# A change to a kernel

A Trainium2 kernel in raw Bass. Each change is traced through the code before it is run; then its result is given, and at the end why.

## The inputs

The reference program's inputs, by name, type and shape:

~~~text
L0_attn_y_all: float32 [4, 2048, 256]
L0_attn_Wq: float32 [64, 256]
L0_attn_bq: float32 [64]
L0_attn_Wk: float32 [64, 256]
L0_attn_bk: float32 [64]
L0_attn_Wv: float32 [64, 256]
L0_attn_bv: float32 [64]
L0_attn_Wo: float32 [256, 64]
L0_attn_bo: float32 [256]
L0_ffn_weight: float32 [256, 256]
L0_ffn_bias: float32 [256]
L1_attn_W_Q: float32 [256, 256]
L1_attn_W_K: float32 [256, 256]
L1_attn_W_V: float32 [256, 256]
L1_attn_W_O: float32 [256, 256]
L1_ffn_W_r: float32 [256, 256]
L1_ffn_W_k: float32 [256, 256]
L1_ffn_W_v: float32 [256, 256]
L1_ffn_mu_r: float32 [256]
L1_ffn_mu_k: float32 [256]
~~~

## The kernel

This version passes the check below. Parts that the changes do not touch are left out, as marked.

~~~python
from contextlib import ExitStack
import numpy as np
import concourse.bass as bass
from concourse import mybir
ALU = mybir.AluOpType
ACT = mybir.ActivationFunctionType
AX = mybir.AxisListType
F32 = mybir.dt.float32
F16 = mybir.dt.float16
BF16 = mybir.dt.bfloat16
I32 = mybir.dt.int32
FP8 = mybir.dt.float8e4
P = 128
B, T, D = 4, 2048, 256
NT = T // P
CH = 512
NQ = T // CH
TPC = CH // P
DC = D // P
EPS = 1e-5
NEG = -1e38
HALF = 64
DK0 = 64
H, DK1 = 16, 16
HG = 4
NHG = H // HG
VW = DK1 + 1
STORED = ((0, 0, 1), (0, 1, 0))
PARTS = 2
PROWS = len(STORED[0]) * DK1
LIFT = 4.0
PSTEPS = 4
UNIT1 = 32768.0
REST = 2 * DK1
MAXROWS = 2
RROWS = REST + MAXROWS
KRING, QRING = 6, 4
STEPS = [(q, kbs) for q in range(NQ) for kbs in [*[(kb,) for kb in range(TPC * q + 1)],
                                                 (TPC * q + 1, TPC * q + 3), (TPC * q + 2,)]]
STEP_AT = {(q, kb): n for n, (q, kbs) in enumerate(STEPS) for kb in kbs}
NSTEP = len(STEPS)
PAIRS0 = [(q, kp) for q in range(NQ) for kp in range(TPC * (q + 1) // 2)]
PAIR_AT = {s: n for n, s in enumerate(PAIRS0)}
CHUNKS = [(b, q) for b in range(B) for q in range(NQ)]
def span(q, kb):
    return max(0, kb - TPC * q) * P
def width(i, c):
    return CH if c < i // TPC else (i % TPC + 1) * P
def chunk_no(b, q):
    return NQ * b + q
def before(b, q, back=1):
    n = chunk_no(b, q) - back
    return CHUNKS[n] if n >= 0 else None
def lane(b, q):
    return q % 2 if b == 0 else 0
def shared(b, q):
    if b == 0:
        return before(b, q, 2) if q >= 2 else None
    return (0, NQ - 2) if (b, q) == (1, 0) else before(b, q)
def parts_slot(b, bl):
    return bl if b == 0 else bl % 2
def parts_before(b, q, bl):
    if b == 0:
        return (0, q - 1, bl) if q else None
    if bl >= 2:
        return (b, q, bl - 2)
    pb, pq = before(b, q)
    return (pb, pq, bl if pb == 0 else bl + 2)
def block_no(b, hg, q):
    return NHG * NQ * b + NQ * hg + q
def block_before(b, hg, q, back):
    n = block_no(b, hg, q) - back
    if n < 0:
        return None
    bb, rest = divmod(n, NHG * NQ)
    return (bb, *divmod(rest, NQ))
def step_no(b, hg, k):
    return (b * NHG + hg) * NSTEP + k
def step_before(b, hg, k, back):
    n = step_no(b, hg, k) - back
    if n < 0:
        return None
    g, kk = divmod(n, NSTEP)
    return (g // NHG, g % NHG, kk)
def first_step(q):
    return STEP_AT[q, 0]
def final_step(q):
    return STEP_AT[q, TPC * q + 2]
def score_jobs(k):
    q, kbs = STEPS[k]
    if kbs[0] == TPC * q + 2:
        half = CH - span(q, kbs[0])
        return [[(pair, kbs[0], half * pair, half) for pair in range(HG // 2)]]
    jobs = []
    for pair in range(HG // 2):
        pieces, at = [], 0
        for kb in kbs:
# ... lines 98 to 101 left out
def scored_with(b, hg, c):
    return [("scores", (b, hg, k, j)) for k in sorted({STEP_AT[NQ - 1, kb] for kb in range(TPC * c, TPC * (c + 1))})
            for j in range(len(score_jobs(k)))]
def scored_for(b, hg, q):
    return [("scores", (b, hg, k, j)) for k in range(STEP_AT[q, TPC * q], final_step(q) + 1)
            for j in range(len(score_jobs(k)))]
def max_units(b, hg, q):
    return [(b, hg, i, c, g) for i in range(TPC * q, TPC * (q + 1)) for c in range(q + 1) for g in range(HG // 2)
            if c < q or i % TPC in (0, 3) or (i % TPC == 1 and g == 0)]
def max_pieces(i, c, g):
    if c == i // TPC and i % TPC == 0:
        return [(g, i, 0, P), (g, i + 2, P, 3 * P)]
    if c == i // TPC and i % TPC == 1:
        return [(pair, i, 2 * P * pair, 2 * P) for pair in range(HG // 2)]
    return [(g, i, 0, width(i, c))]
BATCH = 600.0
UNIT = BATCH / 40
LEAD = 85.0
PACE0, AHEAD0 = 150.0, 50.0
PACE1, AHEAD1 = 150.0, -110.0
HOP = 0.25
SWITCH = {("F", "R"): 0.31, ("F", "C"): 0.31, ("R", "F"): 0.15, ("R", "C"): 0.15, ("C", "F"): 0.14, ("C", "R"): 0.14,
          ("F", "H"): 0.31, ("R", "H"): 0.15, ("C", "H"): 0.14, ("H", "C"): 0.14, ("H", "F"): 0.14, ("H", "R"): 0.14}
STICK = 100.0
PATIENCE = 0.25
STRETCH, WAYS, MOVE = 25.0, 16, 10.0
HOMES = {"D": (0, 2, 4), "E": (0, 1, 2, 3, 4, 5, 6), "P": (6, 5, 4, 3, 2, 1, 0), "O": (6,), "V": (7,)}
FAR_M, FAR_S = 2, 2
scored, paired = [], []
class State:
    def __init__(self, left, listed, jobs):
        self.left = left
        self.ready = {e: [] for e in ("PE", "DVE", "ACT", "POOL", "SP")}
        for name in listed:
            if not left[name]:
                self.ready[jobs[name][0]].append(name)
        self.ready_at = dict.fromkeys(listed, 0.0)
        self.free_at = dict.fromkeys(self.ready, 0.0)
        self.order = {e: [] for e in self.ready}
        self.vacant = [0.0] * 8
        self.home, self.tenants, self.start = {}, {}, {}
        self.now, self.mode, self.todo, self.work = 0.0, None, len(listed), 0.0
    def copy(self):
        new = State({}, (), {})
        new.now, new.mode, new.todo, new.work = self.now, self.mode, self.todo, self.work
        new.left, new.ready_at, new.free_at = dict(self.left), dict(self.ready_at), dict(self.free_at)
        new.home, new.start, new.vacant = dict(self.home), dict(self.start), list(self.vacant)
        new.ready = {e: list(names) for e, names in self.ready.items()}
        new.order = {e: list(names) for e, names in self.order.items()}
        new.tenants = {n: list(names) for n, names in self.tenants.items()}
        return new
class Order:
    def __init__(self):
        self.jobs = {}
        self.listed = []
    def add(self, eng, kind, item, key, time, *after, lat=0.0, claim=None, free=None, mode=None):
        name = (kind, item)
        assert name not in self.jobs, name
        self.jobs[name] = (eng, key, time, lat, [a for a in after if a is not None and a[1] is not None],
                           claim, free, mode)
        self.listed.append(name)
    def run(self):
        jobs = self.jobs
        for name, (_, _, _, _, after, _, free, _) in jobs.items():
# ... lines 166 to 192 left out
    def weights(self, at, way):
        kinds = sorted({name[0] for name in self.listed if self.jobs[name][0] == "PE"})
        if way == 0:
            return {}
        by = np.random.RandomState(WAYS * at + way).uniform(-MOVE, MOVE, len(kinds))
        return dict(zip(kinds, by))
# ... lines 199 to 202 left out
        now, mode, todo = state.now, state.mode, state.todo
        def possible(name):
            at, claim = ready_at[name], jobs[name][5]
            if claim == "D":
                return max(at, min(max(vacant[n], vacant[n + 1]) for n in HOMES[claim]))
            return max(at, sorted(vacant[n] for n in HOMES[claim])[claim == "E"]) if claim else at
# ... lines 209 to 275 left out
        state.now, state.mode, state.todo = now, mode, todo
def chunk_jobs(o, b, q):
    at = [BATCH * (b - 1) + PACE0 * q + AHEAD0]
    def key(step=1.0):
        at[0] += step
        return at[0]
    c = (b, q)
    p, p2, same = before(b, q), before(b, q, 2), shared(b, q)
    add = o.add
    def norm(ln, *after):
        add("DVE", "stats", (ln, *c), key(), 1.75, *after, ("norm", same and (ln, *same)), ("root", same and (ln, *same)))
        add("POOL", "root", (ln, *c), key(), 1.33, ("stats", (ln, *c)), ("norm", same and (ln, *same)))
        old = (2, *same) if ln == 0 and same else (ln - 1, *c) if ln else None
        add("DVE", "norm", (ln, *c), key(), 1.3, ("root", (ln, *c)),
            ("turn", old))
    def turn(ln, *after):
        add("PE", "turn", (ln, *c), key(), 0.87, ("norm", (ln, *c)), lat=0.1, claim="D", mode="F")
        add("ACT", "turned", (ln, *c), key(), 1.05, ("turn", (ln, *c)), *after, free=("turn", (ln, *c)))
    def both(ln):
        return (("turned", (ln, *c)),)
# ... lines 296 to 330 left out
        old = divmod(n - 2, len(PAIRS0)) if n >= 2 else None
        old = old and (old[0], *PAIRS0[old[1]])
# ... lines 333 to 358 left out
    norm(2, ("addf", (*c, 0)), ("addf", (*c, 1)))
    add("SP", "store x2", c, key(), 0.1, ("addf", (*c, 0)), ("addf", (*c, 1)), lat=3.0)
    turn(2, ("QK0", c), ("V0", c))
    for t in range(TPC):
        n = TPC * chunk_no(b, q) + t - 2
        old = (*CHUNKS[n // TPC], n % TPC) if n >= 0 else None
# ... lines 365 to 368 left out
    for bl in range(4):
        there = parts_before(b, q, bl)
        add("PE", "RT", (*c, bl), key(), 0.43, ("RT", p and (*p, bl)), *[("roped", (*c, t)) for t in range(TPC)], ("put", there), lat=0.1,
            claim="P", mode="F")
        add("ACT", "hi", (*c, bl), key(0.3), 0.49, ("RT", (*c, bl)), ("put", there))
        add("DVE", "res", (*c, bl), key(0.3), 0.61, ("hi", (*c, bl)), free=("RT", (*c, bl)))
        add("SP", "put", (*c, bl), key(0.9), 0.5, ("res", (*c, bl)), lat=4.0)
    for n in range(2):
        add("PE", "V1", (*c, n), key(), 1.71, *both(2), lat=0.1, claim="P", mode="F")
        add("ACT", "v1", (*c, n), key(), 0.5, ("V1", (*c, n)), ("put v", p), free=("V1", (*c, n)))
    add("SP", "put v", c, key(), 0.4, ("v1", (*c, 0)), ("v1", (*c, 1)), lat=4.0)
def head_jobs(o, b, hg):
    add = o.add
    for q in range(NQ):
        pos = BATCH * b + UNIT * (10 * hg + q * (q + 1) // 2)
        me = (b, hg, q)
        slot = block_before(b, hg, q, KRING)
        add("SP", "load k", me, pos - LEAD - 25, 0.15, ("put", (b, q, 2 * (hg // 2) + 1)),
            *(scored_with(*slot) if slot else []), lat=4.5)
        slot = block_before(b, hg, q, QRING)
        add("SP", "load q", me, pos - LEAD - 25, 0.15, ("put", (b, q, 2 * (hg // 2))),
            *(scored_for(*slot) if slot else []), lat=4.5)
        slot = block_before(b, hg, q, 2 * NQ)
        add("SP", "load v", me, pos - 25, 0.1, ("put v", (b, q)),
            *([("values", n[:3]) for _, n in scored_with(*slot) if n[3] == 0] if slot else []), lat=4.0)
        old = block_before(b, hg, q, 1)
        units = max_units(b, hg, q)
        for n, unit in enumerate(units):
# ... lines 397 to 402 left out
            far = paired[-1 - FAR_M] if len(paired) > FAR_M else None
            add("PE", "max", unit, key, 0.215 * size + (0.09 * len(pieces) if c == q else 0), ("load q", me),
                ("load k", (b, hg, c)), ("max d", far and (*far, 1)), lat=0.1, claim="E", mode="R")
            for odd in range(2):
                add("DVE", "max d", (*unit, odd), key, 0.07 * reads + 0.533 * size, ("max", unit),
                    ("nmax", block_before(b, hg, q, 2)), free=(("max", unit), odd))
        end = pos - LEAD + UNIT * (q + 1)
        add("DVE", "nmax", me, end, 0.8, *[("max d", (*unit, odd)) for unit in units for odd in range(2)], ("turnmax", old))
        add("PE", "turnmax", me, end - 20, 0.07, ("nmax", me), lat=0.1, claim="P", mode="C")
        add("DVE", "turnmax d", me, end - 20, 0.13, ("turnmax", me), ("rows", block_before(b, hg, q, 2)),
            free=("turnmax", me))
        add("SP", "rows", me, end - 20, 0.3, ("turnmax d", me), lat=2.6)
        for k in range(first_step(q), final_step(q) + 1):
            kbs = STEPS[k][1]
            key = pos + UNIT * kbs[0] / TPC
            diagonal = kbs[0] >= TPC * q
            two = step_before(b, hg, k, PSTEPS)
            exps = []
            for j, pieces in enumerate(score_jobs(k)):
                size = sum(cols for *_, cols in pieces) / CH
                scored.append((b, hg, k, j))
                far = scored[-1 - FAR_S] if len(scored) > FAR_S else None
                add("PE", "scores", (b, hg, k, j), key + j, 0.215 * size + (0.09 * len(pieces) if diagonal else 0),
                    ("rows", me), *[("load k", (b, hg, c)) for c in sorted({kb // TPC for kb in kbs})],
                    ("exp", far and (*far, 1)), lat=0.1, claim="E", mode="R")
                for odd in range(2):
                    exps.append(("exp", (b, hg, k, j, odd)))
                    add("ACT", *exps[-1], key + j + odd / 2, 0.05 + 0.427 * size,
                        ("scores", (b, hg, k, j)), ("values", two), lat=0.1, free=(("scores", (b, hg, k, j)), odd))
            size = sum(CH - span(q, kb) for kb in kbs) / CH
            add("PE", "values", (b, hg, k), key + 5, 0.84 * size, *exps,
                ("load v", (b, hg, kbs[0] // TPC)), ("values", (b, hg, k - 1) if kbs[0] else None), lat=0.1,
                claim="V" if kbs[0] == 0 else None, mode="C")
        end = pos + UNIT * (q + 1)
        add("ACT", "copy out", me, end - 20, 0.49, ("values", (b, hg, final_step(q))),
            ("turnout", block_before(b, hg, q, 2)), free=("values", (b, hg, first_step(q))))
        add("PE", "turnout", me, end + 2, 0.43, ("copy out", me), lat=0.1, claim="P", mode="F")
        add("DVE", "out", me, end + 2, 0.63, ("turnout", me), ("put att", block_before(b, hg, q, 2)),
            free=("turnout", me))
        add("SP", "put att", me, end + 2, 0.1, ("out", me), lat=3.0)
def tail_jobs(o, b, q):
    at = [BATCH * (b + 1) + PACE1 * q + AHEAD1]
    def key(step=1.0):
        at[0] += step
        return at[0]
    c = (b, q)
    p, p2 = before(b, q), before(b, q, 2)
    add = o.add
    lent = (0, NQ - 1) if c == (0, 0) else None
    add("SP", "load x2", c, key(), 0.1, ("store x2", c), ("store y", p2),
        *[("put", (0, NQ - 1, bl)) for bl in (2, 3) if c in ((0, 0), (0, 1))], lat=4.0)
    add("SP", "load att", c, key(), 0.1, *[("put att", (b, hg, q)) for hg in range(NHG)],
        ("turn", p and ("A", *p)), lat=4.0)
    def turn(ln, source, *after):
        add("PE", "turn", (ln, *c), key(), 0.87, source, lat=0.1, claim="D", mode="F")
        add("ACT", "turned", (ln, *c), key(), 1.05, ("turn", (ln, *c)), *after, free=("turn", (ln, *c)))
    def both(ln):
        return (("turned", (ln, *c)),)
    turn("A", ("load att", c), *[("V", p and (*p, n)) for n in range(2)],
         *[("QK1", lent and (*lent, t)) for t in range(TPC)], *[("V1", lent and (*lent, n)) for n in range(2)])
    for n in range(2):
        add("PE", "WO1", (*c, n), key(), 1.71, *both("A"), lat=0.1, claim="P", mode="F")
        add("DVE", "add1", (*c, n), key(), 0.62, ("WO1", (*c, n)), ("load x2", c), free=("WO1", (*c, n)))
    add("DVE", "stats", (3, *c), key(), 1.75, ("add1", (*c, 0)), ("add1", (*c, 1)), ("norm", p and (3, *p)),
        ("root", p and (3, *p)))
    add("POOL", "root", (3, *c), key(), 1.33, ("stats", (3, *c)), ("norm", p and (3, *p)))
    add("DVE", "norm", (3, *c), key(), 1.3, ("root", (3, *c)), ("turn", p and (3, *p)), ("turn", lent and (2, *lent)))
    add("POOL", "carry", c, key(), 0.2, *[("mix", p and (*p, i)) for i in range(2)],
        *[("prod", p and (*p, i)) for i in range(2)])
    turn(3, ("norm", (3, *c)), ("carry", c))
    for i in (1, 0):
        add("ACT", "prod", (*c, i), key(), 1.2, *both(3), ("carry", c),
            *[(("R", "K")[i], p and (*p, n)) for n in range(2)], *[("RT", lent and (*lent, bl)) for bl in range(4)])
        add("DVE", "mix", (*c, i), key(), 1.33, ("prod", (*c, i)), *both(3))
    for n in range(2):
        add("PE", "K", (*c, n), key(), 1.71, ("mix", (*c, 1)), lat=0.1, claim="P", mode="F")
        add("ACT", "relu", (*c, n), key(), 0.5, ("K", (*c, n)), *[("WO1", (*c, m)) for m in range(2)],
            free=("K", (*c, n)))
        add("POOL", "sq", (*c, n), key(), 1.04, ("relu", (*c, n)))
    for n in range(2):
        add("PE", "R", (*c, n), key(), 1.71, ("mix", (*c, 0)), lat=0.1, claim="P", mode="F")
        add("ACT", "gate", (*c, n), key(), 0.5, ("R", (*c, n)), ("addv", p and (*p, n)),
            lent and (("FFN", lent) if n else ("scores0", (*lent, TPC * NQ // 2 - 1))), free=("R", (*c, n)))
    for n in range(2):
        add("PE", "V", (*c, n), key(), 1.71, ("sq", (*c, 0)), ("sq", (*c, 1)), lat=0.1, claim="P", mode="F")
        add("DVE", "gated", (*c, n), key(), 0.6, ("V", (*c, n)), ("gate", (*c, n)), free=("V", (*c, n)))
        add("POOL", "addv", (*c, n), key(), 1.24, ("gated", (*c, n)))
    add("SP", "store y", c, key(), 0.1, ("addv", (*c, 0)), ("addv", (*c, 1)), lat=3.0)
def schedule():
    o = Order()
    for b, q in CHUNKS:
        chunk_jobs(o, b, q)
    for b in range(B):
        for hg in range(NHG):
            head_jobs(o, b, hg)
    for b, q in CHUNKS:
        tail_jobs(o, b, q)
    return o, o.run()
PLAN, ORDER = schedule()
COUNT, _seen = {}, {}
for _eng in ("PE", "DVE", "ACT", "POOL", "SP"):
    for _kind, _item in ORDER[_eng]:
        _seen[_kind] = _seen.get(_kind, 0) + 1
        COUNT[_kind, _item] = _seen[_kind]
KINDS = [k for k in _seen if k not in ("load x", "store x2", "put", "put v", "load k", "load q", "load v", "rows",
                                       "rows0", "put att", "load att", "load x2", "store y")]
FREED_BY = {"turn": "turned", "V0": "v0", "max0": "max0 d", "turnmax0": "turnmax0 d", "wtotal": "wbase", "scores0": "exp0", "FFN": "ffn",
            "QK1": "rope", "RT": "res", "V1": "v1", "max": "max d", "turnmax": "turnmax d", "scores": "exp",
            "turnout": "out", "WO1": "add1", "R": "gate", "K": "relu", "V": "gated"}
TENANT_BEFORE = {}
# ... lines 513 to 515 left out
REPEAT, FILL, LEAST, FIRST = 0.23, 0.8, 0.7, 14
def repeats():
    out, done, mode = {}, 0.0, None
# ... lines 519 to 531 left out
        mode = md
    return out
VACATED = {n: {} for n in range(8)}
# ... lines 535 to 540 left out
REPEATS = repeats()
def freed(name, n):
    kind, item = name
# ... lines 544 to 555 left out
    def __init__(self, eng, sems):
        self.eng, self.sems, self.made = eng, sems, {}
    def wait_ge(self, sem, count):
        if self.made.get(sem, 0) < count:
            self.made[sem] = count
            self.eng.wait_ge(self.sems[sem], count)
    def job(self, kind, item):
        if item is not None:
            self.wait_ge(kind, COUNT[kind, item])
def build(nc, x_in, y_out, w):
    ctx = ExitStack()
    with ctx:
        def sb(name, shape, dt):
            return ctx.enter_context(nc.sbuf_tensor(name, shape, dt))
        psum = ctx.enter_context(nc.psum_tensor("psum", [P, 8 * CH], F32))
        def bank(n, lo=0, hi=CH, rows=P, row=0):
            return psum[row:row + rows, n * CH + lo:n * CH + hi]
        def home(kind, item):
            return bank(PLAN.home[kind, item][0])
        def two_banks(kind, item):
            n = PLAN.home[kind, item][0]
            return psum[:, n * CH:(n + 2) * CH].rearrange("p (h n) -> p h n", h=2)
        def tiles(ap, size):
            return ap.rearrange("p (t v) -> p t v", v=size)
# ... lines 580 to 584 left out
        ones0 = sb("ones0", [P, P], BF16)
        cos = sb("cos", [P, NT, DK1], F32)
        sin = sb("sin", [P, NT, DK1], F32)
        wqk0 = sb("wqk0", [P, DC, 2 * DK0], F32)
        bqk0 = sb("bqk0", [P, 2], F32)
# ... lines 590 to 620 left out
        rec0 = sb("rec0", [P, TPC], F32)
        mx0 = sb("mx0", [P, 2, TPC, NQ], F32)
        nmax0 = sb("nmax0", [P, 2, TPC], F32)
        nmaxb0 = sb("nmaxb0", [P, 2, MAXROWS, TPC], BF16)
        nmaxT0 = sb("nmaxT0", [MAXROWS * TPC, 2, P], BF16)
        tmp16 = sb("tmp16", [P, 2, 2 * D], F16)
        rcos = sb("rcos", [P, 2, 2 * D], F32)
        roped = sb("roped", [P, TPC, 2 * D], F32)
        parts = sb("parts", [P, 2, PARTS, CH], F16)
        wnorm = sb("wnorm", [P, 4, 2], F32)
        vst = sb("vst", [P, TPC, H, VW], F32)
        kst = sb("kst", [P, KRING, HG // 2, CH], F16)
        qst = sb("qst", [P, QRING, HG // 2, CH], F16)
        vs = sb("vs", [P, 2, NT, HG * VW], F32)
        probs = sb("probs", [P, PSTEPS * HG, CH], F32)
        osb = sb("osb", [P, 2, CH], F32)
        ast = sb("ast", [P, 2, TPC, HG * DK1], F32)
        mx1 = sb("mx1", [P, 2, HG, TPC, NQ], F32)
        nmax1 = sb("nmax1", [P, 2, HG // 2, TPC], F32)
        nmaxb = sb("nmaxb", [P, MAXROWS, 2, HG // 2, TPC], F16)
        nmaxT1 = sb("nmaxT1", [HG * MAXROWS * TPC, 2, P], F16)
        rec = sb("rec", [P, TPC, HG], F32)
        xp = sb("xp", [P, 2, TPC, D], F32)
        attc = sb("attc", [P, TPC, D], F32)
        xn3 = sb("xn3", [P, TPC, D], F32)
        attT = sb("attT", [P, DC, CH], F32)
        x3T = sb("x3T", [P, DC, 1 + CH], F32)
        xrk = sb("xrk", [P, 2, DC, CH], F32)
        gate = sb("gate", [P, 2, 2 * D], F32)
        kact = attT
        lent_parts = xp[:, :, :, :].rearrange("p s t d -> p (s t d)").bitcast(F16)[:, 0:2 * PARTS * CH]
        lent_parts = lent_parts.rearrange("p (r n c) -> p r n c", r=2, n=PARTS)
        def split(b, bl):
            slot = parts_slot(b, bl)
            return parts[:, slot, :, :] if slot < 2 else lent_parts[:, slot - 2, :, :]
        xns, xnTs, qds = (xn, xn3), (xnT, attT), (qd, gate[:, 0, :])
        xqTs = (xqT, gate[:, 1, 0:CH // 2].bitcast(FP8).rearrange("p (c n) -> p c n", c=DC))
        wsquares, wones = xrk[:, 0, :, :], xrk[:, 1, 0, 0:P]
        ropeds = (roped, xrk[:, :, :, :].rearrange("p i c n -> p (i c) n"))
        x2_dram = nc.dram_tensor("x2_dram", [B, T, D], F32, kind="Internal").ap()
        att_dram = nc.dram_tensor("att_dram", [B, T, D], F32, kind="Internal").ap()
        qk_dram = nc.dram_tensor("qk_dram", [B, 2, H, len(STORED[0]), DK1, T], F16, kind="Internal").ap()
        v_dram = nc.dram_tensor("v_dram", [B, NHG, P, NT, HG * VW], F32, kind="Internal").ap()
        names = KINDS + ["weights", "weights f", "weights b", "weights r", "weights q", "weights later", "ones", "const", "ready", "ready later", "chain d", "chain p",
                         "chain s", "spread", "apart"]
        names += [f"load x {i}" for i in range(2)] + [f"store x2 {i}" for i in range(2)]
        names += [f"put {i}" for i in range(4)] + ["put v", "rows0", "load att"]
        names += [f"load k {i}" for i in range(KRING)] + [f"load q {i}" for i in range(QRING)]
        names += [f"rows {i}" for i in range(QRING)] + [f"load v {i} {c}" for i in range(2) for c in range(NQ)]
        names += [f"put att {i}" for i in range(2)]
        names += [f"load x2 {i}" for i in range(2)] + [f"store y {i}" for i in range(2)]
        S = {name: ctx.enter_context(nc.semaphore("s_" + name.replace(" ", "_"))) for name in names}
        W0, W1 = 16 * 8, 16 * 5
        NIDENT, NCONST = 13, 26
        def x_loaded(wt, b, q):
            wt.wait_ge(f"load x {q % 2}", 16 * (chunk_no(b, q) // 2 + 1))
        def x2_stored(wt, b, q):
            wt.wait_ge(f"store x2 {q % 2}", 16 * (chunk_no(b, q) // 2 + 1))
        def y_stored(wt, b, q):
            wt.wait_ge(f"store y {q % 2}", 16 * (chunk_no(b, q) // 2 + 1))
        def x2_loaded(wt, b, q):
            wt.wait_ge(f"load x2 {q % 2}", 16 * (chunk_no(b, q) // 2 + 1))
        def parts_put(wt, b, q, bl):
            wt.wait_ge(f"put {bl}", 16 * len(STORED[0]) * (chunk_no(b, q) + 1))
        def v_put(wt, b, q):
            wt.wait_ge("put v", 16 * NHG * (chunk_no(b, q) + 1))
        def rows0_written(wt, b, q):
            wt.wait_ge("rows0", 32 * (chunk_no(b, q) + 1))
        def k_loaded(wt, b, hg, c):
            n = block_no(b, hg, c)
            wt.wait_ge(f"load k {n % KRING}", 32 * (n // KRING + 1))
        def q_loaded(wt, b, hg, q):
            n = block_no(b, hg, q)
            wt.wait_ge(f"load q {n % QRING}", 32 * (n // QRING + 1))
        def rows_written(wt, b, hg, q):
            n = block_no(b, hg, q)
            wt.wait_ge(f"rows {n % QRING}", 64 * (n // QRING + 1))
        def v_loaded(wt, b, hg, c):
            wt.wait_ge(f"load v {hg % 2} {c}", 16 * ((NHG * b + hg) // 2 + 1))
        def att_put(wt, b, hg, q):
            n = block_no(b, hg, q)
            wt.wait_ge(f"put att {n % 2}", 16 * (n // 2 + 1))
        def att_loaded(wt, b, q):
            wt.wait_ge("load att", 16 * (chunk_no(b, q) + 1))
        def moments(ln, b, q):
            return ln + 4 * lane(b, q) if ln < 3 else 3
        def turned(wt, ln, b, q):
            wt.job("turned", (ln, b, q))
        block = ctx.enter_context(nc.Block())
        @block.sync
        def _(sp):
            wt = Waits(sp, S)
            def cw(a):
                return a.rearrange("(c p) n -> p c n", p=P)
            raw = roped[:, 0, :].rearrange("p (c d) -> p c d", c=DC)
            def load_x(b, q):
                sp.dma_start(xs[:, q % 2, :, :], x_in[b, CH * q:CH * (q + 1), :].rearrange(
                    "(t p) d -> p t d", p=P)).then_inc(S[f"load x {q % 2}"], 16)
            load_x(0, 0)
            for dst, src in [
                (wqk0[:, :, :], cw(w["wqk0"])), (bqk0[0:DK0, :], w["bqk0"]), (bqk0[DK0:P, :], w["bqk0"]),
                (wv0[:, :, :], cw(w["wv0"])),
            ]:
                sp.dma_start(dst, src).then_inc(S["weights"], 16)
            sp.dma_start(raw, cw(w["wf"])).then_inc(S["weights f"], 16)
            load_x(0, 1)
            for rows in (slice(0, DK0), slice(DK0, P)):
                sp.dma_start(wo0[rows, 0:D], w["wo0"]).then_inc(S["weights"], 16)
            sp.dma_start(bf[:, :], w["bf"].rearrange("(a d) -> a d", a=1).broadcast_to([P, D])
                         ).then_inc(S["weights b"], 16)
            for kind, item in ORDER["SP"]:
# ... lines 732 to 738 left out
                elif kind == "store x2":
                    b, q = item
                    wt.job("addf", (b, q, 0))
                    wt.job("addf", (b, q, 1))
                    sp.dma_start(x2_dram[b, CH * q:CH * (q + 1), :].rearrange("(t p) d -> p t d", p=P),
                                 xs[:, q % 2, :, :]).then_inc(S[f"store x2 {q % 2}"], 16)
                elif kind == "rows0":
# ... lines 746 to 749 left out
                    for row in (REST, HALF + REST):
                        sp.dma_start(nm0[row:row + MAXROWS, at, :], nmaxT0[:, at, :]).then_inc(S["rows0"], 16)
                    if item == (0, 0):
                        for dst, src in [(cos, w["cos"]), (sin, w["sin"])]:
                            sp.dma_start(dst[:, :, :], src.rearrange("(t p) d -> p t d", p=P)
                                         ).then_inc(S["weights r"], 16)
                    elif item == (0, NQ - 1):
                        for dst, src in [(wo1, w["wo1"]), (wr, w["wr"]), (wk, w["wk"]), (wv, w["wv"])]:
                            sp.dma_start(dst[:, :, :], cw(src)).then_inc(S["weights later"], 16)
                        sp.dma_start(mu[:, :, :], w["mu"]).then_inc(S["weights later"], 16)
                elif kind == "put":
                    b, q, bl = item
                    half, side = divmod(bl, 2)
                    wt.job("res", item)
                    for n, part in enumerate(STORED[side]):
                        rows = qk_dram[b, side, 8 * half:8 * (half + 1), n, :, CH * q:CH * (q + 1)]
                        sp.dma_start(rows, split(b, bl)[:, part, :]).then_inc(S[f"put {bl}"], 16)
                elif kind == "put v":
                    b, q = item
                    wt.job("v1", (b, q, 0))
                    wt.job("v1", (b, q, 1))
                    for hg in range(NHG):
                        sp.dma_start(v_dram[b, hg, :, TPC * q:TPC * (q + 1), :],
                                     vst[:, :, HG * hg:HG * (hg + 1), :].rearrange("p t h v -> p t (h v)")
                                     ).then_inc(S["put v"], 16)
                elif kind in ("load k", "load q"):
                    b, hg, c = item
# ... lines 777 to 780 left out
                    if side:
                        slot, into = n % KRING, kst
                        old = block_before(b, hg, c, KRING)
                        users = scored_with(*old) if old else []
                    else:
                        slot, into = n % QRING, qst
                        old = block_before(b, hg, c, QRING)
                        users = scored_for(*old) if old else []
# ... lines 789 to 792 left out
                    for odd in range(2):
                        heads = slice(HG * hg + odd, HG * (hg + 1), 2)
                        of = qk_dram[b, side, heads, :, :, cols].rearrange("g n d t -> n d g t")
                        sp.dma_start(into[HALF * odd:HALF * odd + PROWS, slot, :, :],
                                     of.rearrange("n d g t -> (n d) g t")).then_inc(loaded, 16)
                elif kind == "load v":
                    b, hg, c = item
                    v_put(wt, b, c)
                    old = block_before(b, hg, c, 2 * NQ)
                    for _, user in scored_with(*old) if old else []:
                        wt.job("values", user[:3])
                    sp.dma_start(vs[:, hg % 2, TPC * c:TPC * (c + 1), :],
                                 v_dram[b, hg, :, TPC * c:TPC * (c + 1), :]).then_inc(S[f"load v {hg % 2} {c}"], 16)
                elif kind == "rows":
                    n = block_no(*item)
                    wt.job("turnmax d", item)
                    for odd in range(2):
                        for row in range(MAXROWS):
                            at = 8 * (2 * row + odd)
                            sp.dma_start(qst[HALF * odd + PROWS + row:HALF * odd + PROWS + row + 1, n % QRING, :, :],
                                         nmaxT1[at:at + 8, n % 2, :]).then_inc(S[f"rows {n % QRING}"], 16)
                elif kind == "put att":
                    b, hg, q = item
                    n = block_no(*item)
                    wt.job("out", item)
                    sp.dma_start(att_dram[b, CH * q:CH * (q + 1), HG * DK1 * hg:HG * DK1 * (hg + 1)].rearrange(
                        "(t p) v -> p t v", p=P), ast[:, n % 2, :, :]).then_inc(S[f"put att {n % 2}"], 16)
                elif kind == "load att":
                    b, q = item
                    for hg in range(NHG):
                        att_put(wt, b, hg, q)
                    old = before(b, q)
                    if old:
                        wt.job("turn", ("A", *old))
                    sp.dma_start(attc[:, :, :], att_dram[b, CH * q:CH * (q + 1), :].rearrange(
                        "(t p) d -> p t d", p=P)).then_inc(S["load att"], 16)
                elif kind == "load x2":
                    b, q = item
                    if (b, q) in ((0, 0), (0, 1)):
                        for bl in (2, 3):
                            parts_put(wt, 0, NQ - 1, bl)
                    x2_stored(wt, b, q)
                    old = before(b, q, 2)
                    if old:
                        y_stored(wt, *old)
                    sp.dma_start(xp[:, q % 2, :, :], x2_dram[b, CH * q:CH * (q + 1), :].rearrange(
                        "(t p) d -> p t d", p=P)).then_inc(S[f"load x2 {q % 2}"], 16)
                elif kind == "store y":
                    b, q = item
                    wt.job("addv", (b, q, 0))
                    wt.job("addv", (b, q, 1))
                    sp.dma_start(y_out[b, CH * q:CH * (q + 1), :].rearrange("(t p) d -> p t d", p=P),
                                 xp[:, q % 2, :, :]).then_inc(S[f"store y {q % 2}"], 16)
                else:
                    raise AssertionError(kind)
            y_stored(wt, B - 1, NQ - 2)
            y_stored(wt, B - 1, NQ - 1)
        @block.gpsimd
        def _(pool):
            wt = Waits(pool, S)
            done = S["const"]
            fresh = [(ident[:, :], 0.0), (identh[:, :, :], 0.0), (maskk[:, :, :], 0.0), (maskq[:, :, :], 0.0),
                     (ones0[:, :], 0.0), (mhalf[:, :], -0.5), (nm0[:, :, :], 0.0), (bvcol[:, :], 1.0),
                     (vst[:, :, :, DK1:VW], 1.0), (wo0[:, D:D + 1], 1.0)]
            n = 0
            for rows, value in fresh:
# ... lines 859 to 989 left out
        def _(act):
            wt = Waits(act, S)
            def cw(a):
                return a.rearrange("(c p) n -> p c n", p=P)
            for dst, src in [(bv0[:, :], w["bv0"].rearrange("(d a) -> d a", a=1)),
                             (boc[:, :], w["bo0"].rearrange("(a d) -> a d", a=1).broadcast_to([P, D]))]:
                act.dma_start(dst, src).then_inc(S["weights"], 16)
            for dst, src in [
                (wqk1[:, :, :], cw(w["wqk1"])), (wv1[:, :, :], cw(w["wv1"])),
            ]:
                act.dma_start(dst, src).then_inc(S["weights q"], 16)
            for kind, item in ORDER["ACT"]:
                if kind == "turned":
# ... lines 1003 to 1085 left out
                elif kind == "v1":
# ... lines 1087 to 1091 left out
                    act.activation(vst[:, 2 * n:2 * n + 2, :, 0:DK1].rearrange("p t h d -> p (t h) d"),
                                   tiles(home("V1", item), DK1), ACT.Copy).then_inc(S["v1"], 1)
                elif kind == "exp":
                    b, hg, k, j, odd = item
# ... lines 1096 to 1102 left out
                    else:
                        half = pieces[0][3]
                        dst = probs[:, at + odd:at + HG:2, 0:half]
                        src = src.rearrange("p (g n) -> p g n", n=half)
                    act.activation(dst, src, ACT.Exp, scale=DK1 ** -0.5 / LIFT ** 2).then_inc(S["exp"], 1)
                elif kind == "copy out":
                    b, hg, q = item
# ... lines 1110 to 1147 left out
        def _(dve):
            wt = Waits(dve, S)
            links = [0]
            def link(ins):
                links[0] += 1
                ins.then_inc(S["chain d"], 1)
                wt.wait_ge("chain d", links[0])
# ... lines 1155 to 1172 left out
            def later_weights():
                wt.wait_ge("weights later", W1)
                dve.tensor_scalar(wv[:, :, :], wv[:, :, :], 0.5, None, ALU.mult).then_inc(S["ready later"], 1)
                dve.tensor_scalar(omu[:, :, :], mu[:, :, :], -1.0, 1.0, ALU.mult, ALU.add
                                  ).then_inc(S["ready later"], 1)
            for kind, item in ORDER["DVE"]:
# ... lines 1179 to 1301 left out
                elif kind == "rope":
# ... lines 1303 to 1310 left out
                    wt.job("QK1", item)
                    half = DK1 // 2
                    src = home("QK1", item).rearrange("p (h d) -> p h d", d=DK1)
                    to_cos = rcos[:, t % 2, :].rearrange("p (h d) -> p h d", d=DK1)
                    to_sin = ropeds[lane(b, q)][:, t, :].rearrange("p (h d) -> p h d", d=DK1)
                    cs = cos[:, TPC * q + t, :].unsqueeze(1)
                    sn = sin[:, TPC * q + t, :].unsqueeze(1)
                    dve.tensor_tensor(to_cos, src, cs.broadcast_to([P, 2 * H, DK1]), ALU.mult)
                    dve.tensor_tensor(to_sin[:, :, 0:half], src[:, :, half:DK1],
                                      sn[:, :, 0:half].broadcast_to([P, 2 * H, half]), ALU.mult)
                    dve.tensor_tensor(to_sin[:, :, half:DK1], src[:, :, 0:half],
                                      sn[:, :, half:DK1].broadcast_to([P, 2 * H, half]), ALU.mult
                                      ).then_inc(S["rope"], 1)
                elif kind == "res":
# ... lines 1325 to 1328 left out
                elif kind == "max d":
# ... lines 1330 to 1333 left out
                    pieces = max_pieces(i, c, g)
                    src = PLAN.home["max", item[:5]][odd]
                    if pieces[0][0] == pieces[-1][0]:
                        for _, tile, at, cols in pieces:
                            ins = dve.tensor_reduce(mx1[:, n % 2, 2 * g + odd, tile % TPC, c:c + 1],
                                                    bank(src, at, at + cols), AX.X, ALU.max)
                    else:
                        cols = pieces[0][3]
                        ins = dve.tensor_reduce(mx1[:, n % 2, odd:HG:2, i % TPC, c],
                                                tiles(bank(src, 0, cols * len(pieces)), cols), AX.X, ALU.max)
                    ins.then_inc(S["max d"], 1)
                elif kind == "nmax":
# ... lines 1346 to 1351 left out
                    for odd in range(2):
                        ins = dve.tensor_reduce(nmax1[:, odd, :, :], mx1[:, n % 2, odd:HG:2, :, 0:q + 1], AX.X, ALU.max,
                                                negate=True)
                    link(ins)
                    link(dve.tensor_scalar(nmaxb[:, 0, :, :, :], nmax1[:, :, :, :], 1.0 / UNIT1, None, ALU.mult))
                    ins = dve.scalar_tensor_tensor(out=nmaxb[:, 1, :, :, :].rearrange("p o g t -> p (o g t)"),
                                                   in0=nmax1[:, :, :, :].rearrange("p o g t -> p (o g t)"), scalar=1.0 / UNIT1,
                                                   in1=nmaxb[:, 0, :, :, :].rearrange("p o g t -> p (o g t)"),
                                                   op0=ALU.mult, op1=ALU.subtract)
                    ins.then_inc(S["nmax"], 1)
                elif kind == "turnmax d":
                    b, hg, q = item
                    n = block_no(*item)
                    old = block_before(b, hg, q, 2)
                    if old:
                        rows_written(wt, *old)
                    wt.job("turnmax", item)
                    dve.tensor_copy(nmaxT1[:, n % 2, :], home("turnmax", item).bitcast(F16)[0:32, 0:P]
                                    ).then_inc(S["turnmax d"], 1)
                elif kind == "out":
                    b, hg, q = item
                    n = block_no(*item)
                    old = block_before(b, hg, q, 2)
                    if old:
                        att_put(wt, *old)
                    wt.job("turnout", item)
                    wt.job("out", block_before(b, hg, q, 1))
                    ps = home("turnout", item).rearrange("p (t h v) -> p t h v", t=TPC, h=HG)
                    link(dve.reciprocal(rec[:, :, :], ps[:, :, :, DK1]))
                    dve.tensor_tensor(ast[:, n % 2, :, :].rearrange("p t (h v) -> p t h v", h=HG),
                                      ps[:, :, :, 0:DK1], rec[:, :, :].unsqueeze(3).broadcast_to([P, TPC, HG, DK1]),
                                      ALU.mult).then_inc(S["out"], 1)
                elif kind == "add1":
                    b, q, n = item
                    x2_loaded(wt, b, q)
                    wt.job("WO1", item)
                    x = xp[:, q % 2, 2 * n:2 * n + 2, :].rearrange("p t d -> p (t d)")
                    dve.tensor_tensor(x, home("WO1", item), x, ALU.add).then_inc(S["add1"], 1)
                elif kind == "mix":
                    b, q, i = item
                    turned(wt, 3, b, q)
                    wt.job("prod", item)
                    for c in range(DC):
                        ins = dve.scalar_tensor_tensor(out=xrk[:, i, c, :], in0=x3T[:, c, 1:1 + CH],
                                                        scalar=mu[:, i, c:c + 1], in1=xrk[:, i, c, :],
                                                        op0=ALU.mult, op1=ALU.add)
                    ins.then_inc(S["mix"], 1)
                elif kind == "gated":
                    b, q, n = item
                    wt.job("gate", item)
                    wt.job("V", item)
                    dve.scalar_tensor_tensor(out=gate[:, n, :], in0=gate[:, n, :], scalar=1.0, in1=home("V", item),
                                             op0=ALU.add, op1=ALU.mult).then_inc(S["gated"], 1)
                else:
                    raise AssertionError(kind)
        @block.tensor
        def _(pe):
            wt = Waits(pe, S)
            def claimed(kind, item):
                for old, n in TENANT_BEFORE.get((kind, item), ()):
                    wt.job(*freed(old, n))
            wt.wait_ge("const", NIDENT)
            wt.wait_ge("chain d", 1)
            def repeat(kind, item):
                n, old, times = REPEATS[kind, item]
                if old:
                    wt.job(*freed(old, n))
                wt.wait_ge("const", NIDENT + 1)
                for _ in range(times):
                    pe.matmul(bank(n).rearrange("p (a b) -> p a b", b=P), identb[:, :],
                              identb[:, :].unsqueeze(1).broadcast_to([P, CH // P, P]), start=True, stop=True)
            for kind, item in ORDER["PE"]:
                if (kind, item) in REPEATS:
                    repeat(kind, item)
                claimed(kind, item)
                if kind == "turn":
                    ln, b, q = item
                    if ln == "A":
                        att_loaded(wt, b, q)
                        src = attc
                    else:
                        wt.job("norm", item)
                        src = xn3 if ln == 3 else xns[lane(b, q)]
                    two = two_banks(kind, item)
                    for c in range(DC):
                        for t in range(TPC):
                            ins = pe.transpose(two[:, c, P * t:P * (t + 1)], src[:, t, P * c:P * (c + 1)], ident[:, :])
                    ins.then_inc(S["turn"], 1)
                elif kind == "QK0":
                    b, q = item
                    wt.wait_ge("weights", W0)
                    turned(wt, 0, b, q)
                    for c in range(DC):
                        ins = pe.matmul(home(kind, item), wqk0[:, c, :],
                                        xnTs[lane(b, q)][:, c, :], start=(c == 0), stop=(c == DC - 1))
                    ins.then_inc(S["QK0"], 1)
                elif kind == "V0":
                    b, q = item
                    wt.wait_ge("weights", W0)
                    turned(wt, 0, b, q)
                    ps = home(kind, item)
                    for t in range(TPC):
                        for c in range(DC):
                            ins = pe.matmul(ps[:, DK0 * t:DK0 * (t + 1)], xnTs[lane(b, q)][:, c, P * t:P * (t + 1)], wv0[:, c, :],
                                            start=(c == 0), stop=(c == DC - 1))
# ... lines 1457 to 1488 left out
                elif kind == "scores0":
# ... lines 1490 to 1507 left out
                    if 2 * kp >= TPC * q:
                        for part in range(2):
                            for odd in range(2):
                                rows = slice(HALF * odd, HALF * (odd + 1))
                                lo = span(q, 2 * kp + odd) - off
                                upto = HALF * (part + 1)
                                ins = pe.matmul(two[:, odd, lo:lo + upto], identh[rows, part, :],
                                                maskk[rows, part, 0:upto], start=False, stop=(part == 1))
                    ins.then_inc(S["scores0"], 1)
                elif kind == "values0":
# ... lines 1518 to 1708 left out
def rope_tables():
    theta = (np.float32(1.0) / np.float32(10000.0) ** (np.arange(0, DK1, 2, dtype=np.float32) / np.float32(DK1)))
    angle = np.outer(np.arange(T, dtype=np.float32), theta.astype(np.float32)).astype(np.float32)
    angle = np.concatenate([angle, angle], axis=-1)
    sign = np.where(np.arange(DK1) < DK1 // 2, np.float32(-1), np.float32(1))
    return np.cos(angle).astype(np.float32), (np.sin(angle) * sign).astype(np.float32)
# ... lines 1715 to 1727 left out
def kernel(**inputs):
    import concourse.bacc as bacc
    from concourse.bass_utils import run_bass_kernel_spmd
    nc = bacc.Bacc("TRN2", target_bir_lowering=False, num_devices=1)
    x, w = arrays(inputs)
    x_in = nc.dram_tensor("x_in", x.shape, F32, kind="ExternalInput").ap()
    aps = {k: nc.dram_tensor("w_" + k, v.shape, F32, kind="ExternalInput").ap() for k, v in w.items()}
    y = nc.dram_tensor("y_out", (B, T, D), F32, kind="ExternalOutput").ap()
    build(nc, x_in, y, aps)
    r = run_bass_kernel_spmd(nc, [{"x_in": x, **{"w_" + k: v for k, v in w.items()}}], core_ids=[0])
    return r.results[0]["y_out"]
~~~

## The check

Each version is built for the chip and then run in the instruction-level simulator with its race detector on. The run must end, and the outputs must be finite and agree with the reference within bounds. A version can fail by a data race, a semaphore race, a deadlock, NaN or inf, wrong values, a read of memory that it has not written, or a refusal by the build. The simulator fills memory that was never written with NaN and refuses most reads of bytes that still belong to an earlier tile. The race detector takes semaphore waits and drains, with what follows from them, as order. Queue order serves between TensorE's matmuls and transposes, except in the row-tile case below; on another engine it does not order a compute instruction's write after an earlier compute instruction's read, whatever the distance. It also counts as data races, when nothing orders them, two engines on one PSUM bank and 32-partition quadrant, reads included; two matmuls from different row tiles of one tiling mode into one bank and quadrant; and two Pool instructions in which different Q7 cores both read or both write the same 16 partitions, the cores being counted from each operand's start partition. A wait on an engine's compute instruction covers its earlier compute instructions. Most reads of SBUF or PSUM bytes last written under another tensor's name are refused, padding included.

## Change 1, to the kernel above

~~~diff
--- before.py
+++ after.py
@@ -42,6 +42,7 @@
 PAIRS0 = [(q, kp) for q in range(NQ) for kp in range(TPC * (q + 1) // 2)]
 PAIR_AT = {s: n for n, s in enumerate(PAIRS0)}
 CHUNKS = [(b, q) for b in range(B) for q in range(NQ)]
+LAST_CHUNK, LAST_BLOCK = (B - 1, NQ - 1), (B - 1, NHG - 1, NQ - 1)
 def span(q, kb):
     return max(0, kb - TPC * q) * P
 def width(i, c):
@@ -439,7 +440,8 @@
         add("PE", "turnout", me, end + 2, 0.43, ("copy out", me), lat=0.1, claim="P", mode="F")
         add("DVE", "out", me, end + 2, 0.63, ("turnout", me), ("put att", block_before(b, hg, q, 2)),
             free=("turnout", me))
-        add("SP", "put att", me, end + 2, 0.1, ("out", me), lat=3.0)
+        if me != LAST_BLOCK:
+            add("SP", "put att", me, end + 2, 0.1, ("out", me), lat=3.0)
 def tail_jobs(o, b, q):
     at = [BATCH * (b + 1) + PACE1 * q + AHEAD1]
     def key(step=1.0):
@@ -451,10 +453,11 @@
     lent = (0, NQ - 1) if c == (0, 0) else None
     add("SP", "load x2", c, key(), 0.1, ("store x2", c), ("store y", p2),
         *[("put", (0, NQ - 1, bl)) for bl in (2, 3) if c in ((0, 0), (0, 1))], lat=4.0)
-    add("SP", "load att", c, key(), 0.1, *[("put att", (b, hg, q)) for hg in range(NHG)],
-        ("turn", p and ("A", *p)), lat=4.0)
+    add("SP", "load att", c, key(), 0.1, *[("put att", (b, hg, q)) for hg in range(NHG) if (b, hg, q) != LAST_BLOCK],
+        ("turn", ("A", *p) if p and c != LAST_CHUNK else None), ("load att", p if c == LAST_CHUNK else None), lat=4.0)
+    direct = ("out", LAST_BLOCK if c == LAST_CHUNK else None)
     def turn(ln, source, *after):
-        add("PE", "turn", (ln, *c), key(), 0.87, source, lat=0.1, claim="D", mode="F")
+        add("PE", "turn", (ln, *c), key(), 0.87, source, direct if ln == "A" else None, lat=0.1, claim="D", mode="F")
         add("ACT", "turned", (ln, *c), key(), 1.05, ("turn", (ln, *c)), *after, free=("turn", (ln, *c)))
     def both(ln):
         return (("turned", (ln, *c)),)
@@ -642,6 +645,7 @@
         rec = sb("rec", [P, TPC, HG], F32)
         xp = sb("xp", [P, 2, TPC, D], F32)
         attc = sb("attc", [P, TPC, D], F32)
+        attl = sb("attl", [P, TPC, D], F32)
         xn3 = sb("xn3", [P, TPC, D], F32)
         attT = sb("attT", [P, DC, CH], F32)
         x3T = sb("x3T", [P, DC, 1 + CH], F32)
@@ -820,11 +824,15 @@
                 elif kind == "load att":
                     b, q = item
                     for hg in range(NHG):
-                        att_put(wt, b, hg, q)
+                        if (b, hg, q) != LAST_BLOCK:
+                            att_put(wt, b, hg, q)
                     old = before(b, q)
-                    if old:
+                    if old and item != LAST_CHUNK:
                         wt.job("turn", ("A", *old))
-                    sp.dma_start(attc[:, :, :], att_dram[b, CH * q:CH * (q + 1), :].rearrange(
+                    if item == LAST_CHUNK:
+                        att_loaded(wt, *old)
+                    into, upto = (attl, HG * DK1 * (NHG - 1)) if item == LAST_CHUNK else (attc, D)
+                    sp.dma_start(into[:, :, 0:upto], att_dram[b, CH * q:CH * (q + 1), 0:upto].rearrange(
                         "(t p) d -> p t d", p=P)).then_inc(S["load att"], 16)
                 elif kind == "load x2":
                     b, q = item
@@ -1378,7 +1386,8 @@
                     wt.job("out", block_before(b, hg, q, 1))
                     ps = home("turnout", item).rearrange("p (t h v) -> p t h v", t=TPC, h=HG)
                     link(dve.reciprocal(rec[:, :, :], ps[:, :, :, DK1]))
-                    dve.tensor_tensor(ast[:, n % 2, :, :].rearrange("p t (h v) -> p t h v", h=HG),
+                    into = attl[:, :, HG * DK1 * hg:HG * DK1 * (hg + 1)] if item == LAST_BLOCK else ast[:, n % 2, :, :]
+                    dve.tensor_tensor(into.rearrange("p t (h v) -> p t h v", h=HG),
                                       ps[:, :, :, 0:DK1], rec[:, :, :].unsqueeze(3).broadcast_to([P, TPC, HG, DK1]),
                                       ALU.mult).then_inc(S["out"], 1)
                 elif kind == "add1":
@@ -1429,6 +1438,9 @@
                     if ln == "A":
                         att_loaded(wt, b, q)
                         src = attc
+                        if (b, q) == LAST_CHUNK:
+                            wt.job("out", LAST_BLOCK)
+                            src = attl
                     else:
                         wt.job("norm", item)
                         src = xn3 if ln == 3 else xns[lane(b, q)]
~~~

### Trace

1. The hunks in order.
- `LAST_CHUNK` = (3, 3) and `LAST_BLOCK` = (3, 3, 3) are new names.
- `head_jobs` no longer plans "put att" for `LAST_BLOCK`.
- `tail_jobs`: "load att" (3,3) drops the put of `LAST_BLOCK` and the turn of chunk (3,2), and gains "load att" of (3,2). Turn "A" gains a dependency on "out" of `LAST_BLOCK` for the last chunk.
- `attl` is new: [128, 4, 256] fp32, 4096 bytes per partition.
- SP "load att": waits changed as in the plan. The last load goes to `attl[:, :, 0:192]`.
- DVE "out": `LAST_BLOCK` writes `attl[:, :, 192:256]` instead of `ast`.
- PE turn "A" of (3,3): an extra wait on "out", and source `attl`.

2. Does the planner code accept the new arguments? `add` keeps only entries with `a is not None and a[1] is not None`. For an ordinary chunk `direct` is ("out", None) and is dropped. For ln 3 the argument is None and is dropped. `("load att", p if c == LAST_CHUNK else None)` is ("load att", (3, 2)) at the last chunk only, a listed job. `direct` is assigned before `turn` is called. For chunk (0,0), `p and c != LAST_CHUNK` is false and gives None. Every name resolves.

3. Who still names the removed job ("put att", (3,3,3))? DVE "out" names `block_before(..., 2)`; block 63 would be two back only from block 65, which does not exist. "load att" names it only under the new filter. SP runs `for kind, item in ORDER["SP"]`, so the DMA disappears with the plan entry. "put att" is not in `KINDS`, so no COUNT-based wait uses it.

4. "put att" semaphore values. Block numbers for (3, hg, 3) are 48 + 4·hg + 3: 51, 55, 59, 63, all on `put att 1`. The last load now waits for 51, 55 and 59, the largest being 16·(29+1) = 480. Block 61 brings 496; block 63 would have brought 512, and no one waits for 512. Could block 61's increments fill in for 59's? "out" of 61 waits `att_put` of 59 before it writes `ast[:, 1]`, and the put of 61 waits on that "out", so 480 is complete before 61 is issued. Middle trip, chunk (3,2): blocks 50, 54, 58, 62 on `put att 0`, unchanged, up to 512. First trip, chunk (0,0): blocks 0, 4, 8, 12, unchanged.

5. "load att" semaphore. Each load adds 16. Chunk (3,2) is number 14, so its full count is 240; (3,3) brings 256. Formerly the turn of (3,2) stood between the two loads, because that turn waits for 240. With that wait gone, could two DMAs be in flight on one semaphore, the case the Trainium skill (DMA: Bandwidth & Descriptors) warns about? SP now runs `att_loaded(wt, *old)`, a wait for 240, before issuing the last load. PE's wait for 240 cannot be met by the last load's increments. This closes, and the wait is on a DMA already issued: the plan places load (3,2) before load (3,3) on SP.

6. Does dropping the turn wait expose a buffer? It protected `attc` from being overwritten while PE reads it for (3,2). The last load writes `attl`, which nothing else touches, so there is no write after read. SP's later jobs may have drawn order from it: "load x2" for (3,3) writes `xp` slot 1 and has its own waits, `x2_stored` and `y_stored` of (3,1). "store y" waits on "addv". Neither needs the removed wait.

7. Who writes the bytes of `attl`? The row has 256 columns. HG·DK1·(NHG−1) = 16·4·3 = 192, so the DMA writes 0..191 of each of four t rows. "out" writes 64·3 .. 64·4 = 192..255. The ranges are disjoint and complete, with no DMA/DVE overlap. The DRAM source is columns 0..191, written by the puts of hg 0, 1, 2, all waited for. Columns 192..255 of that chunk in `att_dram` are never written and never read.

8. PE's read. `att_loaded(wt, 3, 3)` asks 256, meaning all sixteen loads landed, since each earlier one was complete before the last. `wt.job("out", LAST_BLOCK)` waits on the count the plan gives this job. The increment sits on the `tensor_tensor` that writes `attl`, and successive "out" jobs are tied by `wt.job("out", block_before(...,1))`. Both writers are ordered before the transposes. The transpose slices `src[:, t, P*c:P*(c+1)]` fit [128, 4, 256].

9. Is a cycle possible? "out" 63 needs "turnout" 63 on PE, which needs "copy out" on ACT. Turn "A" (3,3) on PE comes after "out" in the plan through `direct`, so "turnout" precedes it in PE's order. SP's load no longer depends on "out" 63 and only waits for the puts of earlier blocks and for load (3,2). Could turn (A,3,3) now come before turn (A,3,2)? Its load depends on load (3,2), and its key is 150 higher. Even a swapped order would leave distinct buffers and COUNT values drawn from the actual order. The three bank pairs in `HOMES["D"]` are claimed under the planner, and `claimed` waits for the former tenants. Parts of `run` are left out; the printed dependencies form no cycle.

10. Does the turned output need the removed link? `turned` "A" writes `attT`, also `kact`, which V of (3,2) reads. The plan keeps ("V", (3,2,n)) before it. The ACT lines that wait are left out, but the removed SP link was only to turn (A,3,2), which comes before V (3,2) and so never protected that read.

11. Operand legality. DVE output: t step 256, h step 16, v step 1; h and v merge into 64, leaving at most three free dims, within the three 3-D patterns the Trainium skill (DVE: scalar operands, raw-bit mode, write accounting and state across instructions) gives for the tensor_tensor layout. There is one PSUM tensor, `ps`, and `rec` is in SBUF. The `link` on the reciprocal is kept. The retained `att_put` of block 61 is redundant and can be met. DMA: destination [128, 4, 192], partition in dim 0, rows of 768 bytes, shapes equal to the source. The transposes are fp32 SBUF reads against `ident`, as with `attc`.

12. Space. Growth is 4 KiB per partition. The declarations between `ones0` and `rec0` are largely left out, so no total can be formed. The borrowing of `xp`, `gate`, `xrk` and `attT` shows that space is valued, so a refusal remains a residual risk. No semaphore is added.

13. Weighing. No race, cycle or unwritten byte was found. The riskiest new access is PE's read of `attl[:, :, 192:256]` straight after DVE wrote it; `wt.job("out", LAST_BLOCK)` closes it. The doubled use of `load att` is closed by `att_loaded(wt, *old)`. What remains is the unformed SBUF total and the hidden planner code. The forecast is that the version passes.

Verdict before the run: it passes the check (chance of passing: 85 in 100).

### Result

The version passed the check. It also gave the right result on a Trainium2 chip.

## Why change 1 passed

A near version failed with a semaphore race:

~~~text
SemaphoreRace: PE (I-37665) waits for semaphore $191 s_load_att >= 208, which can be met by SP (I-2347) (incremented it to 208) and also by SP (I-2358) (incremented it to 224): on hardware the wait may pass after either.
~~~

From that version to this one:

~~~diff
--- before.py
+++ after.py
@@ -455,5 +455,5 @@
         *[("put", (0, NQ - 1, bl)) for bl in (2, 3) if c in ((0, 0), (0, 1))], lat=4.0)
     add("SP", "load att", c, key(), 0.1, *[("put att", (b, hg, q)) for hg in range(NHG) if (b, hg, q) != LAST_BLOCK],
-        ("turn", ("A", *p) if p and c != LAST_CHUNK else None), lat=4.0)
+        ("turn", ("A", *p) if p and c != LAST_CHUNK else None), ("load att", p if c == LAST_CHUNK else None), lat=4.0)
     direct = ("out", LAST_BLOCK if c == LAST_CHUNK else None)
     def turn(ln, source, *after):
@@ -830,4 +830,6 @@
                     if old and item != LAST_CHUNK:
                         wt.job("turn", ("A", *old))
+                    if item == LAST_CHUNK:
+                        att_loaded(wt, *old)
                     into, upto = (attl, HG * DK1 * (NHG - 1)) if item == LAST_CHUNK else (attc, D)
                     sp.dma_start(into[:, :, 0:upto], att_dram[b, CH * q:CH * (q + 1), 0:upto].rearrange(
~~~

The easiest place to break was the shared semaphore `load att`. `att_loaded` computes `16 * (chunk_no(b, q) + 1)`, so it presumes that the loads are issued in chunk order and that no later one can fill an earlier count. The old wait on turn "A" of the previous chunk ensured both. The change drops it for the last chunk, whose load needs only the puts of head groups 0 to 2.

The near version dropped it with nothing in its place. Its race is at 208 and 224, the counts of the thirteenth and fourteenth loads, not at 240 and 256. So the plan likely moved the last chunk's load up beside that of (3, 0), which needs the put of head group 3. Which of I-2347 and I-2358 is that load is not named.

Two lines restore the rule. `("load att", p if c == LAST_CHUNK else None)` makes the plan put load (3, 3) after load (3, 2). `att_loaded(wt, *old)` makes SP wait for 240 before issuing it, so only it can bring 256. The rule against a wait whose count a second DMA in flight on the same semaphore can fill comes from the Trainium skill (DMA: Bandwidth & Descriptors), and the message reports a breach of it. The SP wait without the planner edge, not run, could stand ahead of the load it waits for.

The trace in hindsight. Step 5 decided it: it asked about two loads on one semaphore and closed it with `att_loaded(wt, *old)` and the plan's order. It considered only 240 and 256. It did not see that without the new planner edge the last load can move several places earlier, as 208 and 224 indicate, and step 13 credits the SP wait alone.

Step 6 is false in "which nothing else touches": DVE "out" also writes `attl`, columns 192 to 255, and PE reads it. Its conclusion stands, since no earlier reader of `attl` exists.

Steps 9 and 12 rested partly on left-out lines, `run` and the missing buffer declarations. The result settles both: the plan has no cycle and the 4096 bytes fit.

To carry over. When one DMA of a series on a shared counting semaphore loses the dependency that serialised it, check both that the planner still issues the series in the order the counts assume and that each DMA is issued after the previous full count has arrived or after the waits for that count.
